# A change to a kernel

A Trainium2 kernel in raw Bass. Each change is traced through the code before it is run; then its result is given, and at the end why.

## The inputs

The reference program's inputs, by name, type and shape:

~~~text
x: float32 [16, 128, 256]
ctx_768: float32 [16, 128, 192]
mask_BxS_bk0: bool [16, 128]
g_xattn: float32 [1]
g_ffn: float32 [1]
L0_xattn_Wq: float32 [256, 256]
L0_xattn_Wkv: float32 [512, 192]
L0_ffn_w_router: float32 [256, 8]
L0_ffn_fc1_w: float32 [8, 256, 512]
L0_ffn_fc2_w: float32 [8, 256, 256]
L0_ffn_gate_w: float32 [256, 512]
L0_ffn_up_w: float32 [256, 512]
L0_ffn_down_w: float32 [512, 256]
~~~

## The kernel

This version passes the check below. Parts that the changes do not touch are left out, as marked.

~~~python
from contextlib import ExitStack
import numpy as np
import concourse.bass as bass
from concourse import mybir
ALU = mybir.AluOpType
ACT = mybir.ActivationFunctionType
F32 = mybir.dt.float32
F32R = mybir.dt.float32r
BF16 = mybir.dt.bfloat16
I32 = mybir.dt.int32
U32 = mybir.dt.uint32
U8 = mybir.dt.uint8
AX_X = mybir.AxisListType.X
P = 128
HEADS = 16
HD = 16
PIECES = 6
VW = HD + 1
NV = 96
Q_SLOTS = [(0, 0), (1, 1), (2, 2), (3, 0), (4, 1), (5, 0)]
K_SLOTS = [(0, 0), (1, 0), (2, 0), (3, 1), (4, 1), (5, 2)]
TURN = 8
CLAMPED = "the tables are clamped to this range on the chip"
HEAD = 5
EPS = 1e-5
TWO_ONES = float(np.array([0x3F803F80], np.uint32).view(np.float32)[0])
class Group:
    def __init__(self, i, c):
        self.i, self.c = i, c
        self.par = c % 2
    def n(self, k, d=0, plus=0):
        const = k * (self.c + d) + plus
        return const if isinstance(self.i, int) else self.i * (2 * k) + const
    def turns(self, k, d=0):
        const = k * ((self.c + d) // 2 + 1)
        return const if isinstance(self.i, int) else self.i * k + const
class Tile:
    def __init__(self, i, c):
        self.i, self.c = i, c
    def n(self, plus=0):
        return self.c + plus if isinstance(self.i, int) else self.i * TURN + (self.c + plus)
    def laps(self, d, more=0):
        const = 16 * ((self.c + d) // 4 + more)
        return const if isinstance(self.i, int) else self.i * (4 * TURN) + const
    def since(self, first):
        return not isinstance(self.i, int) or self.c >= first
def build_program(nc, x, ctx_t, mask, gates, wq, wk, wv, w_router, fc1, fc2, gate_w, up_w, down_w, out):
    T, D = x.shape
    B = T // P
    G = B // 2
    TG = 2 * P
    KC = ctx_t.shape[0]
    E = w_router.shape[2]
    FI = fc1.shape[2] // 2
    ISH = gate_w.shape[2]
    R = T + P
    NULL_ROW = E * R
    NT = (2 * T + E * (P - 1)) // P
    ROW = D + 2
    CH = 4
    NCH = B // CH
    NJ = ISH // P
    xs = nc.dram_tensor("dispatched", (NULL_ROW + P, ROW), F32, kind="Internal").ap()
    ys = nc.dram_tensor("expert_rows", (2 * T, D), F32, kind="Internal").ap()
# ... lines 65 to 67 left out
    with ExitStack() as es:
        start = {}
        def sb(name, shape, dt=F32):
            start[name] = (nc.sbuf_base + 31) // 32 * 32
            return es.enter_context(nc.sbuf_tensor(name, shape, dt))
        def over(name, place, shape, words=0):
            return nc.alloc_sbuf_tensor_at(name, shape, F32R, offset=start[place] + 4 * words)
        def sem(name):
            return es.enter_context(nc.semaphore(name))
# ... lines 77 to 88 left out
        gate_s = sb("gate_s", [P, 2, ISH])
        up_s = sb("up_s", [P, 2, ISH])
        down_s = sb("down_s", [P, NJ, D])
        x_all = sb("x_all", [P, B, D])
        xt_all = sb("xt_all", [P, 2, T])
# ... lines 94 to 109 left out
        before = sb("before", [P, P], BF16)
# ... lines 111 to 176 left out
        gate_hi, gate_lo = over("gate_hi", "work", [P, 2, ISH]), over("gate_lo", "gate_s", [P, 2, ISH])
        up_hi, up_lo = over("up_hi", "work", [P, 2, ISH], 2 * ISH), over("up_lo", "up_s", [P, 2, ISH])
        down_hi, down_lo = over("down_hi", "work", [P, NJ, D], 4 * ISH), over("down_lo", "down_s", [P, NJ, D])
        xt_hi = over("xt_hi", "hid_0", [P, 4, CH * P])
        xt_lo = over("xt_lo", "xt_all", [P, 2, T])
        hid_hi = over("hid_hi", "stacks", [P, NJ, CH * P], 4096)
        hid_lo = over("hid_lo", "stacks", [P, NJ, CH * P], 4096 + NJ * CH * P)
        sil_sh = sig_0[:, :, :]
# ... lines 185 to 200 left out
        ps = es.enter_context(nc.psum_tensor("ps", [P, 8, 512], F32))
# ... lines 202 to 210 left out
        sums = [ps[:, 4 + t, 0:D] for t in range(CH)]
# ... lines 212 to 222 left out
        S = {n: sem(n) for n in names}
# ... lines 224 to 240 left out
        x2t_done, xt_ok, xt_out, router_done, lg_read = (S["x2t_done"], S["xt_ok"], S["xt_out"], S["router_done"],
                                                         S["lg_read"])
# ... lines 243 to 248 left out
        gu_done, sil_ok, hid_ok, down_done, base_ok = (S["gu_done"], S["sil_ok"], S["hid_ok"], S["down_done"],
                                                       S["base_ok"])
# ... lines 251 to 253 left out
        xst_done, xst_ok, h_done, silm_ok, act_ok = (S["xst_done"], S["xst_ok"], S["h_done"], S["silm_ok"],
                                                     S["act_ok"])
        actt_done, actt_ok, y_done, y_ok, dst_ok = (S["actt_done"], S["actt_ok"], S["y_done"], S["y_ok"],
                                                    S["dst_ok"])
        fhi_ok, flo_ok, high_ok, low_ok = S["fhi_ok"], S["flo_ok"], S["high_ok"], S["low_ok"]
        f2hi_ok, f2lo_ok, ahi_ok = S["f2hi_ok"], S["f2lo_ok"], S["ahi_ok"]
        xlo_ok, prod_ok, hhi_ok = S["xlo_ok"], S["prod_ok"], S["hhi_ok"]
        y_added, sig_ok, out_done = S["y_added"], S["sig_ok"], S["out_done"]
        def held(eng, value):
            return value if isinstance(value, int) else eng.to_reg(value)
        def attention_steps(eng, body):
            def step(i, c):
                body(Group(i, c), now=0 <= c < G, soon=-1 <= c < G - 1, later=c < G - 2, past=c >= 1)
            step(0, -2)
            step(0, -1)
            step(0, 0)
            with eng.Fori(0, (G - 4) // 2) as i:
                step(i, 1)
                step(i, 2)
            for c in range(G - 3, G + 1):
                step(0, c)
        def expert_steps(eng, body, load=None):
            def run(i, c, n):
                values = load(i, c, n) if load else None
                for r in range(n):
                    body(Tile(i, c + r), *([values[r]] if load else []))
            turns = (NT - HEAD) // TURN
            run(0, 0, HEAD)
            with eng.Fori(0, turns) as i:
                run(i, HEAD, TURN)
            run(0, HEAD + TURN * turns, NT - HEAD - TURN * turns)
# ... lines 285 to 289 left out
            def load_k(g, par, count):
                if g.c >= 1:
                    old = held(sp, g.n(4))
                    sp.wait_ge(small_in, 32)
                    sp.wait_ge(st_done, old)
                for piece, ready in ((0, k1_ok), (1, k2_ok), (2, k3_ok)):
                    sp.wait_ge(ready, count)
                    for s, p in K_SLOTS:
                        if p == piece:
                            sp.dma_start(k_st[HD * s:HD * s + HD, par].rearrange("p h t -> p (h t)"),
                                         k_pc[:, p, :]).then_inc(kst[par], 16)
# ... lines 301 to 358 left out
            def first_rows(i, c, n):
                at = base_i[0:1, c:c + n] if isinstance(i, int) else base_i[0:1, bass.ds(i * TURN + c, n)]
                return nc.values_load_multi_w_load_instructions(
                    at, engines=[mybir.EngineType.SP], min_val=0, max_val=NULL_ROW, skip_runtime_bounds_check_because=CLAMPED)[1]
            def load_tile(t, row):
                r = t.c % 4
                if t.since(4):
                    sp.wait_ge(xst_done, t.n(-3))
                    sp.wait_ge(dst_ok, t.n(-3))
                sp.dma_start(xs_in[:, r, :], xs[bass.ds(row, P), :]).then_inc(tile_in[r], 16)
# ... lines 369 to 388 left out
        def _(pool):
# ... lines 390 to 408 left out
            nc.gpsimd.memset(zrow[:, :], 0.0).then_inc(zero_row_ok, 1)
            pool.wait_ge(zero_row_ok, 1)
            nc.gpsimd.dma_start(xs[NULL_ROW:NULL_ROW + P, :], zrow[:, :]).then_inc(scat[1], 16)
            def low_of_fc1(e):
                w = fc1_s[:, 2 * e:2 * e + 2, :]
                pool.wait_ge(fhi_ok, e + 1)
                nc.gpsimd.tensor_tensor(fc1_lo[:, 2 * e:2 * e + 2, :], w, fc1_hi[:, 2 * e:2 * e + 2, :].bitcast(F32),
                                        ALU.subtract).then_inc(flo_ok, 1)
            def third_of_k(g, count):
                pool.wait_ge(k2_ok, count)
                if g.c >= 0:
                    pool.wait_ge(kst[g.par], g.turns(96))
                nc.gpsimd.tensor_tensor(k_pc[:, 2, :], k_rest[:, :], k_pc[:, 1, :], ALU.subtract).then_inc(k3_ok, 1)
            pool.wait_ge(ln1_var, 1)
            nc.gpsimd.tensor_tensor(rs1[:, 0:2], ve1[:, 0:2], mhalf[:, 0:2], ALU.pow).then_inc(rs1_ok, 1)
            def body(g, now, soon, later, past):
                pn = 1 - g.par
                if past:
                    pool.wait_ge(ln2_var, g.n(2))
                    nc.gpsimd.tensor_tensor(rs2[:, 1:2], ve2[:, 1:2], mhalf[:, 0:1], ALU.pow).then_inc(rs2_ok, 1)
                if g.c == -2:
                    third_of_k(g, 1)
                    pool.wait_ge(ln1_var, 2)
                    nc.gpsimd.tensor_tensor(rs1[:, 2:4], ve1[:, 2:4], mhalf[:, 2:4], ALU.pow).then_inc(rs1_ok, 1)
                if g.c >= 0 and soon:
# ... lines 434 to 437 left out
                if now:
                    pool.wait_ge(ln2_var, g.n(2, 0, 1))
                    nc.gpsimd.tensor_tensor(rs2[:, 0:1], ve2[:, 0:1], mhalf[:, 0:1], ALU.pow).then_inc(rs2_ok, 1)
                if past:
                    places, rows = held(pool, g.n(1)), held(pool, g.n(2))
                    pool.wait_ge(pool_link, 5)
                    pool.wait_ge(slots_ok, places)
                    pool.wait_ge(dup_ok, rows)
                    for m in range(4):
                        nc.gpsimd.indirect_dma_start(
                            xs, bass.IndirectOffsetOnAxis(slot_u[:, pn, m:m + 1], 0), row_s[:, pn, m, :], None,
                            bounds_check=NULL_ROW + P - 1, oob_is_err=False).then_inc(scat[pn], 16)
                if later:
                    pool.wait_ge(q2_ok, g.n(1, 3))
                    if g.c >= -1:
                        pool.wait_ge(qst[pn], g.turns(96, 1))
                    nc.gpsimd.tensor_tensor(q_pc[:, 2, :], q_rest[:, :], q_pc[:, 1, :],
                                            ALU.subtract).then_inc(q3_ok, 1)
                if g.c == -1:
                    pool.wait_ge(ln1_var, 3)
                    nc.gpsimd.tensor_tensor(rs1[:, 4:B], ve1[:, 4:B], mhalf[:, 4:B], ALU.pow).then_inc(rs1_ok, 1)
            attention_steps(pool, body)
            for e in range(3, E):
                low_of_fc1(e)
            def low_half(low, w, high):
                nc.gpsimd.tensor_tensor(low, w, high.bitcast(F32), ALU.subtract).then_inc(low_ok, 1)
            def scatter(t):
                r = t.c % 4
                tiles = held(pool, t.n(1))
                pool.wait_ge(pool_link, 5)
                pool.wait_ge(y_ok, tiles)
                pool.wait_ge(dst_ok, tiles)
                nc.gpsimd.indirect_dma_start(
                    ys, bass.IndirectOffsetOnAxis(dst_u[:, r:r + 1], 0), y_out[:, r, :], None,
                    bounds_check=2 * T - 1, oob_is_err=False).then_inc(ysc[r], 16)
                if isinstance(t.i, int):
                    if 1 <= t.c <= 3:
                        pool.wait_ge(down_done, 2 * CH)
                        pool.wait_ge(high_ok, t.c)
                        low, w, high = ((gate_lo, gate_s, gate_hi), (up_lo, up_s, up_hi),
                                        (down_lo, down_s, down_hi))[t.c - 1]
                        low_half(low[:, :, :], w[:, :, :], high[:, :, :])
                    for c in range(2, NCH) if t.c == 4 else ():
                        pool.wait_ge(high_ok, c + 2)
                        tokens = slice(CH * P * c, CH * P * (c + 1))
                        low_half(xt_lo[:, :, tokens], xt_all[:, :, tokens], xt_hi[:, 2 * c - 4:2 * c - 2, :])
            expert_steps(pool, scatter)
        @block.scalar
        def _(sa):
            sa.dma_start(wk_s[:, :, :, :], wk).then_inc(wk_in, 16)
            sa.dma_start(wq_s[:, :, :, :], wq).then_inc(wq_in, 16)
            def first_of_k(g, count, bank):
                sa.wait_ge(k_done, count)
                if g.c >= 0:
                    sa.wait_ge(kst[g.par], g.turns(96))
                nc.scalar.activation(k_pc[:, 0, :], ps[:, bank, :], ACT.Copy).then_inc(k1_ok, 1)
            def second_of_k(count):
                sa.wait_ge(kr_ok, count)
                nc.scalar.activation(k_pc[:, 1, :], k_rest[:, :], ACT.Copy).then_inc(k2_ok, 1)
            def high_of_fc1(e):
                sa.wait_ge(fc1_in, 16 * E)
                nc.scalar.activation(fc1_hi[:, 2 * e:2 * e + 2, :], fc1_s[:, 2 * e:2 * e + 2, :],
                                     ACT.Copy).then_inc(fhi_ok, 1)
            def gate_tanh(j):
                sa.wait_ge(gu_done, j + 1)
                if j >= 2:
                    sa.wait_ge(hid_ok, j - 1)
                nc.scalar.activation(sig_0[:, j % 2], ps[:, 5, :], ACT.Tanh, scale=0.5).then_inc(sig_ok, 1)
            def body(g, now, soon, later, past):
                pn = 1 - g.par
                def exp(j, h):
                    sa.wait_ge(st_done, g.n(4, 0, 2 * j + h + 1))
                    if not (isinstance(g.i, int) and g.c == 0):
                        sa.wait_ge(pv_done, g.n(4, -1, 2 * j + h + 1))
                    nc.scalar.activation(probs[:, 2 * j + h], ps_t, ACT.Exp, scale=HD ** -0.5).then_inc(probs_ok, 1)
                def max_rows(j, d):
# ... lines 514 to 519 left out
                    sa.wait_ge(maxt_done, count)
                    nc.scalar.activation(mx_t[:, j, :], ps_m, ACT.Copy).then_inc(maxt_ok, 1)
                    sa.wait_ge(small_in, 32)
                    sa.wait_ge(maxt_ok, count)
# ... lines 524 to 530 left out
                if soon:
# ... lines 532 to 537 left out
                    nc.scalar.activation(dst, ps[:, 5, :].rearrange("p (j h e) -> p j h e", j=2, h=HEADS),
                                         ACT.Copy).then_inc(v_ok, 1)
                if past:
                    sa.wait_ge(x2t_done, g.n(1))
                    sa.wait_ge(xt_out, g.n(16))
                    nc.scalar.activation(xt_grp[:, :, :], ps_x, ACT.Copy).then_inc(xt_ok, 1)
                if now:
                    exp(0, 0)
                if g.c >= 0 and soon:
                    second_of_k(g.n(1, 2))
                if past:
                    sa.wait_ge(xn2_ok, g.n(2))
                    nc.scalar.activation(row_s[:, pn, 3, 0:D], row_s[:, pn, 2, 0:D], ACT.Copy).then_inc(dup_ok, 1)
                if now:
                    exp(0, 1)
# ... lines 553 to 559 left out
                if later:
                    sa.wait_ge(xnt_done, g.n(1, 3))
                    if g.c >= -1:
                        sa.wait_ge(q_done, g.n(1, 2))
                    nc.scalar.activation(xn_t[:, :, :], ps_b, ACT.Copy).then_inc(xnt_ok, 1)
                if now:
                    exp(1, 0)
                    sa.wait_ge(xn2_ok, g.n(2, 0, 1))
                    nc.scalar.activation(row_s[:, g.par, 1, 0:D], row_s[:, g.par, 0, 0:D],
                                         ACT.Copy).then_inc(dup_ok, 1)
                if later:
                    sa.wait_ge(q_done, g.n(1, 3))
                    if g.c >= -1:
                        sa.wait_ge(qst[pn], g.turns(96, 1))
                    nc.scalar.activation(q_pc[:, 0, :], ps[:, 6, :], ACT.Copy).then_inc(q1_ok, 1)
                if g.c == G - 2:
                    gate_tanh(0)
# ... lines 577 to 580 left out
                if later:
                    sa.wait_ge(qr_ok, g.n(1, 3))
                    nc.scalar.activation(q_pc[:, 1, :], q_rest[:, :], ACT.Copy).then_inc(q2_ok, 1)
                if g.c == -2:
                    sa.wait_ge(gates_done, 1)
                    nc.scalar.activation(tg[:, :], ps_c[:, 0:2], ACT.Tanh).then_inc(tanh_ok, 1)
                if soon:
                    max_rows(0, 1)
                if g.c == G - 2:
                    gate_tanh(1)
                if g.c == G - 1:
                    for e in range(4):
                        high_of_fc1(e)
                    gate_tanh(3)
            attention_steps(sa, body)
            def gate_silu(c, j):
                sa.wait_ge(gu_done, c * NJ + j + 1)
                sa.wait_ge(hid_ok, c * NJ + j - 1)
                nc.scalar.activation(sil_sh[:, j % 2], ps[:, j % 2, :], ACT.Silu).then_inc(sil_ok, 1)
            gate_silu(1, 0)
            gate_silu(1, 1)
            sa.wait_ge(fc2_in, 16 * E)
            sa.wait_ge(table_ok, 1)
            sa.wait_ge(xt_out, 16 * (G + 1))
            sa.wait_ge(scat[0], 64 * (G // 2))
            sa.wait_ge(scat[1], 64 * (G // 2) + 16)
            for e in range(E):
                nc.scalar.activation(fc2_hi[:, 2 * e:2 * e + 2, :], fc2_s[:, 2 * e:2 * e + 2, :],
                                     ACT.Copy).then_inc(f2hi_ok, 1)
            gate_silu(1, 2)
            gate_silu(1, 3)
            def high_half(out, w):
                nc.scalar.activation(out, w, ACT.Copy).then_inc(high_ok, 1)
            def rows_in_halves(t, d):
                par = (t.c + d) % 2
                sa.wait_ge(xst_done, t.n(d + 1))
                if t.since(2 - d):
                    sa.wait_ge(h_done, t.n(d - 1))
                nc.scalar.activation(xs_hi[:, par],
                                     ps[:, par, 0:2 * P].rearrange("p (k t) -> p k t", k=2),
                                     ACT.Copy).then_inc(xst_ok, 1)
            def expert_silu(t, d):
                par = (t.c + d) % 2
                sa.wait_ge(h_done, t.n(d + 1))
                if t.since(2 - d):
                    sa.wait_ge(act_ok, t.n(d - 1))
                nc.scalar.activation(sil[:, par], ps[:, 2 + par, 0:FI], ACT.Silu).then_inc(silm_ok, 1)
            def expert_y(t, d):
                r = (t.c + d) % 4
                sa.wait_ge(y_done, t.n(d + 1))
                if t.since(4 - d):
                    sa.wait_ge(ysc[r], t.laps(d))
                nc.scalar.activation(y_out[:, r, :], ps[:, 5 + r % 2, 0:D], ACT.Copy,
                                     scale=wt[:, r:r + 1]).then_inc(y_ok, 1)
            def step(t):
                if t.c + 2 < NT:
                    rows_in_halves(t, 2)
                if t.c + 1 < NT:
                    expert_silu(t, 1)
                if t.since(1):
                    expert_y(t, -1)
                if isinstance(t.i, int):
                    if t.c < 3:
                        high_half((gate_hi, up_hi, down_hi)[t.c][:, :, :], (gate_s, up_s, down_s)[t.c][:, :, :])
                    elif t.c < 5:
                        if t.c == 3:
                            sa.wait_ge(xt_out, 16 * (G + 1))
                        high_half(xt_hi[:, 2 * t.c - 6:2 * t.c - 4, :],
                                  xt_all[:, :, CH * P * (t.c - 1):CH * P * t.c])
            rows_in_halves(Tile(0, 0), 0)
            rows_in_halves(Tile(0, 0), 1)
            expert_silu(Tile(0, 0), 0)
            expert_steps(sa, step)
            expert_y(Tile(0, NT), -1)
            with sa.Fori(2, NCH) as c:
                for j in range(NJ):
                    gate_silu(c, j)
                    sa.wait_ge(prod_ok, c * NJ + (j + 1 - 2 * NJ))
                    if j == 0:
                        sa.wait_ge(down_done, c * CH)
                    nc.scalar.activation(hid_hi[:, j, :], sil_sh[:, j % 2], ACT.Copy).then_inc(hhi_ok, 1)
        @block.vector
        def _(ve):
            links = [0]
            def link(ins):
                links[0] += 1
                ins.then_inc(dve_link, 1)
                ve.wait_ge(dve_link, links[0])
            def relink():
                if links[0]:
                    ve.wait_ge(dve_link, links[0])
                    ve.sem_clear(dve_link)
                    links[0] = 0
# ... lines 674 to 676 left out
            def stats(b0, b1):
                for b in range(b0, b1):
                    nc.vector.bn_stats(st1[:, b, :], x_all[:, b, :]).then_inc(dve_link, 1)
                links[0] += b1 - b0
                ve.wait_ge(dve_link, links[0])
                for b in range(b0, b1):
                    nc.vector.bn_aggr(mv1[:, b, :], st1[:, b, :]).then_inc(dve_link, 1)
                links[0] += b1 - b0
                ve.wait_ge(dve_link, links[0])
                nc.vector.tensor_scalar(ve1[:, b0:b1], mv1[:, b0:b1, 1], EPS, None, ALU.add).then_inc(ln1_var, 1)
            def first_norm():
                ve.wait_ge(x_in0, 16)
                stats(0, 2)
                ve.wait_ge(small_in, 32)
                link(nc.vector.tensor_copy(mask_f[:, :], mask_u[:, :].bitcast(U8)))
                ve.wait_ge(rs1_ok, 1)
                link(nc.vector.tensor_tensor(rm1[:, 0:2], rs1[:, 0:2], mask_f[:, 0:2], ALU.mult))
            def rest_of_k(g, count, bank):
                ve.wait_ge(k1_ok, count)
                if g.c >= 0:
                    ve.wait_ge(k3_ok, g.n(1, 1))
                nc.vector.tensor_tensor(k_rest[:, :], ps[:, bank, :], k_pc[:, 0, :], ALU.subtract).then_inc(kr_ok, 1)
            def gated(j):
                ve.wait_ge(sig_ok, j + 1)
                link(nc.vector.scalar_tensor_tensor(sig_0[:, j % 2], sig_0[:, j % 2], 1.0, ps[:, 5, :],
                                                    ALU.add, ALU.mult))
                nc.vector.scalar_tensor_tensor(hid_0[:, j, :], sig_0[:, j % 2], 0.5, ps[:, 6, :],
                                               ALU.mult, ALU.mult).then_inc(hid_ok, 1)
            def norm1(g):
                b = g.n(2, 2)
                for j in range(2):
                    at = b + j
                    if isinstance(at, int):
                        src, mean, rstd = x_all[:, at, :], mv1[:, at, 0:1], rm1[:, at:at + 1]
                    else:
                        src = x_all[:, bass.ds(at, 1), :].rearrange("p a d -> p (a d)")
                        mean = mv1[:, bass.ds(at, 1), 0:1].rearrange("p a d -> p (a d)")
                        rstd = rm1[:, bass.ds(at, 1)]
                    nc.vector.tensor_scalar(xn[:, j, :], src, mean, rstd, ALU.subtract, ALU.mult).then_inc(xn_ok, 1)
            def maxima(g, j, h, d=0):
                ve.wait_ge(s_done, g.n(4, d, 2 * j + h + 1))
                nc.vector.reduce_max(mx[:, 8 * h:8 * h + 8], ps_s, AX_X).then_inc(max_ok, 1)
            def pieces(g, j, d=0):
                ve.wait_ge(max_ok, g.n(4, d, 2 * j + 2))
                if not (isinstance(g.i, int) and g.c + d == 0 and j == 0):
                    ve.wait_ge(maxt_done, g.n(2, d, j))
                link(nc.vector.tensor_scalar(mx_pc[:, 0, :], mx[:, :], -1.0, None, ALU.mult))
                link(nc.vector.scalar_tensor_tensor(mx_rest[:, :], mx[:, :], -1.0, mx_pc[:, 0, :],
                                                    ALU.mult, ALU.subtract))
                link(nc.vector.tensor_copy(mx_pc[:, 1, :], mx_rest[:, :]))
                nc.vector.tensor_tensor(mx_pc[:, 2, :], mx_rest[:, :], mx_pc[:, 1, :],
                                        ALU.subtract).then_inc(pieces_ok, 1)
# ... lines 729 to 743 left out
            def norm2(g, j, d=0):
                par = (g.c + d) % 2
                ve.wait_ge(rs2_ok, g.n(2, d, j + 1))
                if j == 0 and g.c + d >= 1:
                    ve.wait_ge(scat[par], g.turns(64, d - 2) + 16 * par)
                b = g.n(2, d, j)
                xb = x_all[:, b, :] if isinstance(b, int) else x_all[:, bass.ds(b, 1), :].rearrange("p a d -> p (a d)")
                nc.vector.tensor_scalar(row_s[:, par, 2 * j, 0:D], xb, mv2[:, j, 0:1], rs2[:, j:j + 1],
                                        ALU.subtract, ALU.mult).then_inc(xn2_ok, 1)
# ... lines 753 to 865 left out
            def sum_and_add(c, at, banks):
                for t in range(CH):
                    ve.wait_ge(down_done, c * CH + t + 1 if c >= 1 else (t | 1) + 1)
                    xb = x_all[:, at + t, :] if isinstance(at, int) else x_all[:, bass.ds(at + t, 1), :].rearrange(
                        "p a d -> p (a d)")
                    nc.vector.scalar_tensor_tensor(xb, banks[t], tg[:, 1:2], xb, ALU.mult, ALU.add
                                                   ).then_inc(base_ok, 1)
            def times(c, j):
                ve.wait_ge(sil_ok, j + 1)
                nc.vector.tensor_tensor(hid_1[:, j, :], ps[:, 2 + j % 2, :], sil_sh[:, j % 2], ALU.mult
                                        ).then_inc(hid_ok, 1)
# ... lines 877 to 900 left out
            link(nc.vector.tensor_scalar(eid_i[:, :], eid_f[:, :], float(E - 1), None, ALU.min))
            nc.vector.tensor_scalar(base_i[:, :], base_g[:, :], float(NULL_ROW), None, ALU.min).then_inc(table_ok, 1)
            sum_and_add(0, 0, sums_0)
            times(1, 1)
# ... lines 905 to 910 left out
            def expert_rows(t, d):
                par = (t.c + d) % 2
                ve.wait_ge(xst_ok, t.n(d + 1))
                if t.since(2 - d):
                    ve.wait_ge(h_done, t.n(d - 1))
                nc.vector.tensor_tensor(xs_lo[:, par],
                                        ps[:, par, 0:2 * P].rearrange("p (k t) -> p k t", k=2), xs_hi[:, par].bitcast(F32),
                                        ALU.subtract).then_inc(xlo_ok, 1)
            def expert_dst(t, d):
                r = (t.c + d) % 4
                ve.wait_ge(tile_in[r], t.laps(d, 1))
                if t.since(4 - d):
                    ve.wait_ge(ysc[r], t.laps(d))
                nc.vector.tensor_copy(wt[:, r:r + 1], xs_in[:, r, D + 1:D + 2])
                nc.vector.tensor_scalar(dst_u[:, r:r + 1], xs_in[:, r, D:D + 1], -1.0, float(2 * T),
                                        ALU.mult, ALU.add).then_inc(dst_ok, 1)
            def expert_act(t, d):
                par = (t.c + d) % 2
                ve.wait_ge(silm_ok, t.n(d + 1))
                if t.since(2 - d):
                    ve.wait_ge(actt_done, t.n(d - 1))
                nc.vector.tensor_tensor(act[:, par], ps[:, 2 + par, FI:2 * FI], sil[:, par], ALU.mult
                                        ).then_inc(act_ok, 1)
            def expert_actt(t):
                par = t.c % 2
                ve.wait_ge(actt_done, t.n(1))
                if t.since(2):
                    ve.wait_ge(y_done, t.n(-1))
                whole = ps[:, 4, 0:2 * P].rearrange("p (k t) -> p k t", k=2)
                nc.vector.tensor_copy(act_hi[:, par], whole).then_inc(ahi_ok, 1)
                ve.wait_ge(ahi_ok, t.n(1))
                nc.vector.tensor_tensor(act_lo[:, par], whole, act_hi[:, par].bitcast(F32),
                                        ALU.subtract).then_inc(actt_ok, 1)
            def step(t):
                if t.c + 2 < NT:
                    expert_rows(t, 2)
                if t.c + 1 < NT:
                    expert_act(t, 1)
                    expert_dst(t, 1)
                expert_actt(t)
# ... lines 951 to 953 left out
            sum_and_add(1, CH, sums)
            expert_act(Tile(0, 0), 0)
            expert_steps(ve, step)
            def add_rows(c):
                ve.wait_ge(y_got[c % 2], 32 * (c // 2 + 1))
                if c < NCH - 1:
                    ve.wait_ge(base_ok, CH * (c + 1))
                xc = x_all[:, CH * c:CH * c + CH, :]
                link(nc.vector.tensor_tensor(xc, xc, y_in[c % 2][:, 0], ALU.add))
                nc.vector.tensor_tensor(xc, xc, y_in[c % 2][:, 1], ALU.add).then_inc(y_added, 1)
            def product(c, j):
                ve.wait_ge(sil_ok, (c - 1) * NJ + j + 1)
                nc.vector.tensor_tensor(sil_sh[:, j % 2], ps[:, 2 + j % 2, :], sil_sh[:, j % 2], ALU.mult
                                        ).then_inc(prod_ok, 1)
            for c in range(2, NCH):
                for j in range(NJ):
                    product(c, j)
                    ve.wait_ge(hhi_ok, (c - 2) * NJ + j + 1)
                    nc.vector.tensor_tensor(hid_lo[:, j, :], sil_sh[:, j % 2], hid_hi[:, j, :].bitcast(F32),
                                            ALU.subtract).then_inc(hid_ok, 1)
                    if j == 1:
                        add_rows(2 * c - 4)
                add_rows(2 * c - 3)
                if c == NCH - 1:
                    ve.wait_ge(y_added, NCH)
                sum_and_add(c, c * CH, sums)
        @block.tensor
        def _(pe):
            def gate_up_1(j):
                if j == 0:
                    pe.wait_ge(xt_out, 16 * 5)
                if j >= 2:
                    pe.wait_ge(hid_ok, NJ + j - 1)
                for w, bank in ((gate_s, j % 2), (up_s, 2 + j % 2)):
                    for k in range(2):
                        last = nc.tensor.matmul(ps[:, bank, :], w[:, k, P * j:P * j + P],
                                                xt_all[:, k, CH * P:2 * CH * P], start=k == 0, stop=k == 1)
                last.then_inc(gu_done, 1)
            def body(g, now, soon, later, past):
                pn = 1 - g.par
                def keys(bank, par, count):
                    for c in range(2):
                        for k in range(2):
                            last = nc.tensor.matmul(ps[:, bank, TG * c:TG * c + TG], wk_s[:, k, c, :],
                                                    ctx_s[:, par, k, :], start=k == 0, stop=k == 1)
                        if c == 0:
                            yield
                    last.then_inc(k_done, 1)
                    yield
                def keys_now(*at):
                    for _ in keys(*at):
                        pass
                def values_proj():
                    if g.c == -1:
                        pe.wait_ge(wv_in, 16)
                        pe.wait_ge(kr_ok, 1)
                    if now:
                        pe.wait_ge(v_ok, g.n(1, 1))
                    for j in range(2):
                        for k in range(2):
                            last = nc.tensor.matmul(ps[:, 5, D * j:D * j + D], ctx_s[:, pn, k, P * j:P * j + P],
                                                    wv_s[:, k, :], start=k == 0, stop=k == 1)
                    last.then_inc(v_done, 1)
                def gate_up_0(j):
                    if j == 0:
                        pe.wait_ge(ffn_in, 48)
                        pe.wait_ge(xt_out, 16 * 3)
                        pe.wait_ge(v_ok, G)
                        pe.wait_ge(kr_ok, G)
                    else:
                        pe.wait_ge(hid_ok, j)
                    for w, bank in ((gate_s, 5), (up_s, 6)):
                        for k in range(2):
                            last = nc.tensor.matmul(ps[:, bank, :], w[:, k, P * j:P * j + P], xt_all[:, k, 0:CH * P],
                                                    start=k == 0, stop=k == 1)
                    last.then_inc(gu_done, 1)
                def scores(j, h, d=0):
                    par = (g.c + d) % 2
                    if not (isinstance(g.i, int) and g.c + d == 0 and j == 0 and h == 0):
                        pe.wait_ge(max_ok, g.n(4, d, 2 * j + h))
                    for n in range(8):
                        at = (slice(0, 96), par, 8 * h + n, slice(P * j, P * j + P))
                        last = nc.tensor.matmul(ps_s[:, n, :], q_st[at], k_st[at], start=True, stop=True)
                    last.then_inc(s_done, 1)
                def scores_t(j, h):
                    if h == 0:
                        pe.wait_ge(rows_in[j], g.n(16, 1))
                    if not (isinstance(g.i, int) and g.c == 0 and j == 0 and h == 0):
                        pe.wait_ge(probs_ok, g.n(4, 0, 2 * j + h))
                    for n in range(8):
                        at = (slice(0, 99), g.par, 8 * h + n, slice(P * j, P * j + P))
                        last = nc.tensor.matmul(ps_t[:, n, :], k_st[at], q_st[at], start=True, stop=True)
                    last.then_inc(st_done, 1)
# ... lines 1047 to 1059 left out
                def max_rows(j, d, bank_read):
                    ready, read = held(pe, g.n(2, d, j + 1)), held(pe, g.n(1))
                    pe.wait_ge(const_ok, 9)
                    if g.c == -1:
                        pe.wait_ge(tanh_ok, 1)
                    if past:
                        pe.wait_ge(bank_read, read)
                    pe.wait_ge(pieces_ok, ready)
                    nc.tensor.matmul(ps_m, mx_pc[:, :, :].rearrange("p c h -> p (c h)"), ident_b[:, :],
                                     is_transpose=True, start=True, stop=True).then_inc(maxt_done, 1)
# ... lines 1070 to 1180 left out
            for j in range(1, NJ):
                gate_up_1(j)
                if j == 1:
                    pe.wait_ge(hid_ok, NJ)
                    for t in range(CH):
                        for i in range(NJ):
                            last = nc.tensor.matmul(sums_0[t], hid_0[:, i, P * t:P * t + P], down_s[:, i, :],
                                                    start=i == 0, stop=i == NJ - 1)
                        last.then_inc(down_done, 1)
            def expert_x(t, d):
                r = (t.c + d) % 4
                pe.wait_ge(tile_in[r], t.laps(d, 1))
                if t.since(2 - d):
                    pe.wait_ge(xlo_ok, t.n(d - 1))
                for k in range(2):
                    last = nc.tensor.matmul(ps[:, r % 2, P * k:P * k + P], xs_in[:, r, P * k:P * k + P], ident[:, :],
                                            is_transpose=True, start=True, stop=True)
                last.then_inc(xst_done, 1)
            def experts_of(i, c, n):
                first = max(c - 1, 0)
                count = n + 2 if not isinstance(i, int) else min(c + n + 1, NT) - first
                at = eid_i[0:1, first:first + count] if isinstance(i, int) else eid_i[0:1, bass.ds(i * TURN + first, count)]
                e = list(nc.values_load_multi_w_load_instructions(
                    at, engines=[mybir.EngineType.PE], min_val=0, max_val=E - 1, skip_runtime_bounds_check_because=CLAMPED)[1])
                if c == 0:
                    e = [None] + e
                e.append(None)
                return [e[r:r + 3] for r in range(n)]
            pe.wait_ge(table_ok, 1)
            first_ids = experts_of(0, 0, HEAD)
            pe.wait_ge(base_ok, CH)
            for i in range(NJ):
                pe.wait_ge(hid_ok, NJ + i + 1)
                if i == NJ - 1:
                    expert_x(Tile(0, 0), 0)
                    expert_x(Tile(0, 0), 1)
                for t in range(CH):
                    last = nc.tensor.matmul(sums[t], hid_1[:, i, P * t:P * t + P], down_s[:, i, :],
                                            start=i == 0, stop=i == NJ - 1)
                    if i == NJ - 1:
                        last.then_inc(down_done, 1)
            def products(out, high, low, x_high, x_low, first, last):
                for n, (a, b) in enumerate(((high, x_high), (high, x_low), (low, x_high))):
                    ins = nc.tensor.matmul(out, a, b, start=first and n == 0,
                                           stop=last and n == 2)
                return ins
            def shared(c):
                def gate_up(j):
                    if j >= 2:
                        pe.wait_ge(prod_ok, c * NJ + (j - 1 - 2 * NJ))
                    for high, low, bank in ((gate_hi, gate_lo, j % 2), (up_hi, up_lo, 2 + j % 2)):
                        for k in range(2):
                            cols = slice(P * j, P * j + P)
                            x_high = xt_hi[:, bass.ds(c * 2 + (k - 4), 1), :].rearrange("p a t -> p (a t)")
                            last = products(ps[:, bank, :], high[:, k, cols], low[:, k, cols], x_high,
                                            xt_lo[:, k, bass.ds(c * (CH * P), CH * P)], k == 0, k == 1)
                    last.then_inc(gu_done, 1)
                def down(j):
                    pe.wait_ge(hid_ok, c * NJ + j + 1)
                    if j == 0:
                        pe.wait_ge(base_ok, c * CH)
                    for t in range(CH):
                        rows = slice(P * t, P * t + P)
                        last = products(sums[t], hid_hi[:, j, rows], hid_lo[:, j, rows], down_hi[:, j, :],
                                        down_lo[:, j, :], j == 0, j == NJ - 1)
                        if j == NJ - 1:
                            last.then_inc(down_done, 1)
                gate_up(0)
                gate_up(1)
                for j in range(NJ):
                    if j + 2 < NJ:
                        gate_up(j + 2)
                    down(j)
            pe.wait_ge(xt_out, 16 * (G + 1))
            pe.wait_ge(fc1_in, 16 * E)
            pe.wait_ge(fc2_in, 16 * E)
            pe.wait_ge(flo_ok, E)
            pe.wait_ge(f2lo_ok, E)
            def expert_h(t, d, e):
                par = (t.c + d) % 2
                pe.wait_ge(xlo_ok, t.n(d + 1))
                if t.since(2 - d):
                    pe.wait_ge(act_ok, t.n(d - 1))
                for k in range(2):
                    w_high = fc1_hi[:, bass.ds(e * 2 + k, 1), :].rearrange("p a n -> p (a n)")
                    w_low = fc1_lo[:, bass.ds(e * 2 + k, 1), :].rearrange("p a n -> p (a n)")
                    last = products(ps[:, 2 + par, :], xs_hi[:, par, k, :], xs_lo[:, par, k, :], w_high, w_low,
                                    k == 0, k == 1)
                last.then_inc(h_done, 1)
            def expert_at(t, d):
                pe.wait_ge(act_ok, t.n(d + 1))
                if t.since(1 - d):
                    pe.wait_ge(actt_ok, t.n(d))
                for k in range(2):
                    last = nc.tensor.matmul(ps[:, 4, P * k:P * k + P], act[:, (t.c + d) % 2, P * k:P * k + P], ident[:, :],
                                            is_transpose=True, start=True, stop=True)
                last.then_inc(actt_done, 1)
            def expert_y(t, d, e):
                par = (t.c + d) % 2
                pe.wait_ge(actt_ok, t.n(d + 1))
                if t.since(2 - d):
                    pe.wait_ge(y_ok, t.n(d - 1))
                for k in range(2):
                    w_high = fc2_hi[:, bass.ds(e * 2 + k, 1), :].rearrange("p a n -> p (a n)")
                    w_low = fc2_lo[:, bass.ds(e * 2 + k, 1), :].rearrange("p a n -> p (a n)")
                    last = products(ps[:, 5 + par, 0:D], act_hi[:, par, k, :], act_lo[:, par, k, :], w_high, w_low,
                                    k == 0, k == 1)
                last.then_inc(y_done, 1)
            final = [None]
            def step(t, e):
                if t.c == 0:
                    expert_h(t, 0, e[1])
                    pe.wait_ge(base_ok, 2 * CH)
                else:
                    expert_at(t, -1)
                if t.c + 2 < NT:
                    expert_x(t, 2)
                if t.c + 1 < NT:
                    expert_h(t, 1, e[2])
                if t.since(1):
                    expert_y(t, -1, e[0])
                final[0] = e[1]
            expert_steps(pe, step, lambda i, c, n: first_ids if c == 0 else experts_of(i, c, n))
            expert_at(Tile(0, NT), -1)
            expert_y(Tile(0, NT), -1, final[0])
            pe.wait_ge(low_ok, 5)
            pe.wait_ge(y_ok, NT)
            with pe.Fori(2, NCH) as c:
                shared(c)
def kernel(x, ctx_768, mask_BxS_bk0, g_xattn, g_ffn, L0_xattn_Wq, L0_xattn_Wkv, L0_ffn_w_router,
           L0_ffn_fc1_w, L0_ffn_fc2_w, L0_ffn_gate_w, L0_ffn_up_w, L0_ffn_down_w):
    import numpy as np
    import concourse.bacc as bacc
    from concourse.bass_utils import run_bass_kernel_spmd
    def tiles(w, p):
        w = np.asarray(w)
        w = w.reshape(*w.shape[:-2], w.shape[-2] // p, p, w.shape[-1])
        return np.moveaxis(w, -2, 0)
    x = np.asarray(x)
    ctx_768 = np.asarray(ctx_768)
    batch, seq, d = x.shape
    cy = ctx_768.shape[2]
    kc = cy // 2
    w_q, w_kv = np.asarray(L0_xattn_Wq), np.asarray(L0_xattn_Wkv)
    fc1, fc2 = tiles(L0_ffn_fc1_w, 128), tiles(L0_ffn_fc2_w, 128)
    arrays = {
        "x": x.reshape(batch * seq, d),
        "ctx_t": ctx_768.reshape(batch * seq, 2, kc).transpose(2, 1, 0),
        "mask": np.ascontiguousarray(np.asarray(mask_BxS_bk0).T).view(np.uint32),
        "gates": np.stack([np.asarray(g_xattn), np.asarray(g_ffn)], axis=1),
        "wq": w_q.reshape(8, 2, 16, 2, 128).transpose(4, 3, 1, 2, 0).reshape(128, 2, 2, 128),
        "wk": w_kv[:d].reshape(8, 2, 16, 2, kc).transpose(4, 3, 1, 2, 0).reshape(kc, 2, 2, 128),
        "wv": w_kv[d:].reshape(d, 2, kc).transpose(2, 1, 0),
        "w_router": tiles(L0_ffn_w_router, 128),
        "fc1": fc1.reshape(128, -1, fc1.shape[-1]),
        "fc2": fc2.reshape(128, -1, fc2.shape[-1]),
        "gate_w": tiles(L0_ffn_gate_w, 128),
        "up_w": tiles(L0_ffn_up_w, 128),
        "down_w": tiles(L0_ffn_down_w, 128),
    }
    arrays = {f"in_{n}": np.ascontiguousarray(a) for n, a in arrays.items()}
    nc = bacc.Bacc("TRN2", target_bir_lowering=False, num_devices=1)
    args = [nc.dram_tensor(n, a.shape, mybir.dt.from_np(a.dtype), kind="ExternalInput").ap()
            for n, a in arrays.items()]
    out = nc.dram_tensor("out", (batch * seq, d), F32, kind="ExternalOutput").ap()
    build_program(nc, *args, out)
    r = run_bass_kernel_spmd(nc, [arrays], core_ids=[0])
    return r.results[0]["out"].reshape(batch, seq, d)
~~~

## The check

Each version is built for the chip and then run in the instruction-level simulator with its race detector on. The run must end, and the outputs must be finite and agree with the reference within bounds. A version can fail by a data race, a semaphore race, a deadlock, NaN or inf, wrong values, a read of memory that it has not written, or a refusal by the build. The simulator fills memory that was never written with NaN and refuses most reads of bytes that still belong to an earlier tile.

## Change 1, to the kernel above

~~~diff
--- before.py
+++ after.py
@@ -470,17 +470,18 @@
                 nc.gpsimd.indirect_dma_start(
                     ys, bass.IndirectOffsetOnAxis(dst_u[:, r:r + 1], 0), y_out[:, r, :], None,
                     bounds_check=2 * T - 1, oob_is_err=False).then_inc(ysc[r], 16)
-                if isinstance(t.i, int):
-                    if 1 <= t.c <= 3:
-                        pool.wait_ge(down_done, 2 * CH)
-                        pool.wait_ge(high_ok, t.c)
-                        low, w, high = ((gate_lo, gate_s, gate_hi), (up_lo, up_s, up_hi),
-                                        (down_lo, down_s, down_hi))[t.c - 1]
-                        low_half(low[:, :, :], w[:, :, :], high[:, :, :])
-                    for c in range(2, NCH) if t.c == 4 else ():
-                        pool.wait_ge(high_ok, c + 2)
-                        tokens = slice(CH * P * c, CH * P * (c + 1))
-                        low_half(xt_lo[:, :, tokens], xt_all[:, :, tokens], xt_hi[:, 2 * c - 4:2 * c - 2, :])
+                if isinstance(t.i, int) and t.c in (1, 3):
+                    c = 2 + t.c // 2
+                    tokens = slice(CH * P * c, CH * P * (c + 1))
+                    pool.wait_ge(high_ok, c + 2)
+                    low_half(xt_lo[:, :, tokens], xt_all[:, :, tokens], xt_hi[:, 2 * c - 4:2 * c - 2, :])
+            for n, (low, w, high) in enumerate(((gate_lo, gate_s, gate_hi), (up_lo, up_s, up_hi),
+                                                (down_lo, down_s, down_hi))):
+                pool.wait_ge(gu_done, 2 * NJ)
+                if n == 2:
+                    pool.wait_ge(down_done, 2 * CH)
+                pool.wait_ge(high_ok, n + 1)
+                low_half(low[:, :, :], w[:, :, :], high[:, :, :])
             expert_steps(pool, scatter)
         @block.scalar
         def _(sa):
@@ -593,12 +594,14 @@
                         high_of_fc1(e)
                     gate_tanh(3)
             attention_steps(sa, body)
-            def gate_silu(c, j):
+            def gate_silu(c, j, bank):
                 sa.wait_ge(gu_done, c * NJ + j + 1)
                 sa.wait_ge(hid_ok, c * NJ + j - 1)
-                nc.scalar.activation(sil_sh[:, j % 2], ps[:, j % 2, :], ACT.Silu).then_inc(sil_ok, 1)
-            gate_silu(1, 0)
-            gate_silu(1, 1)
+                nc.scalar.activation(sil_sh[:, j % 2], ps[:, bank, :], ACT.Silu).then_inc(sil_ok, 1)
+            def high_half(out, w):
+                nc.scalar.activation(out, w, ACT.Copy).then_inc(high_ok, 1)
+            gate_silu(1, 0, 0)
+            gate_silu(1, 1, 1)
             sa.wait_ge(fc2_in, 16 * E)
             sa.wait_ge(table_ok, 1)
             sa.wait_ge(xt_out, 16 * (G + 1))
@@ -607,10 +610,11 @@
             for e in range(E):
                 nc.scalar.activation(fc2_hi[:, 2 * e:2 * e + 2, :], fc2_s[:, 2 * e:2 * e + 2, :],
                                      ACT.Copy).then_inc(f2hi_ok, 1)
-            gate_silu(1, 2)
-            gate_silu(1, 3)
-            def high_half(out, w):
-                nc.scalar.activation(out, w, ACT.Copy).then_inc(high_ok, 1)
+            high_half(gate_hi[:, :, :], gate_s[:, :, :])
+            gate_silu(1, 2, 0)
+            high_half(up_hi[:, :, :], up_s[:, :, :])
+            gate_silu(1, 3, 1)
+            high_half(down_hi[:, :, :], down_s[:, :, :])
             def rows_in_halves(t, d):
                 par = (t.c + d) % 2
                 sa.wait_ge(xst_done, t.n(d + 1))
@@ -639,14 +643,9 @@
                     expert_silu(t, 1)
                 if t.since(1):
                     expert_y(t, -1)
-                if isinstance(t.i, int):
-                    if t.c < 3:
-                        high_half((gate_hi, up_hi, down_hi)[t.c][:, :, :], (gate_s, up_s, down_s)[t.c][:, :, :])
-                    elif t.c < 5:
-                        if t.c == 3:
-                            sa.wait_ge(xt_out, 16 * (G + 1))
-                        high_half(xt_hi[:, 2 * t.c - 6:2 * t.c - 4, :],
-                                  xt_all[:, :, CH * P * (t.c - 1):CH * P * t.c])
+                if isinstance(t.i, int) and t.c in (0, 2):
+                    c = 2 + t.c // 2
+                    high_half(xt_hi[:, 2 * c - 4:2 * c - 2, :], xt_all[:, :, CH * P * c:CH * P * (c + 1)])
             rows_in_halves(Tile(0, 0), 0)
             rows_in_halves(Tile(0, 0), 1)
             expert_silu(Tile(0, 0), 0)
@@ -654,7 +653,7 @@
             expert_y(Tile(0, NT), -1)
             with sa.Fori(2, NCH) as c:
                 for j in range(NJ):
-                    gate_silu(c, j)
+                    gate_silu(c, j, (j + 1) % 2)
                     sa.wait_ge(prod_ok, c * NJ + (j + 1 - 2 * NJ))
                     if j == 0:
                         sa.wait_ge(down_done, c * CH)
@@ -963,7 +962,7 @@
                 nc.vector.tensor_tensor(xc, xc, y_in[c % 2][:, 1], ALU.add).then_inc(y_added, 1)
             def product(c, j):
                 ve.wait_ge(sil_ok, (c - 1) * NJ + j + 1)
-                nc.vector.tensor_tensor(sil_sh[:, j % 2], ps[:, 2 + j % 2, :], sil_sh[:, j % 2], ALU.mult
+                nc.vector.tensor_tensor(sil_sh[:, j % 2], ps[:, 2 + (j + 1) % 2, :], sil_sh[:, j % 2], ALU.mult
                                         ).then_inc(prod_ok, 1)
             for c in range(2, NCH):
                 for j in range(NJ):
@@ -1221,36 +1220,29 @@
                         last.then_inc(down_done, 1)
             def products(out, high, low, x_high, x_low, first, last):
                 for n, (a, b) in enumerate(((high, x_high), (high, x_low), (low, x_high))):
-                    ins = nc.tensor.matmul(out, a, b, start=first and n == 0,
-                                           stop=last and n == 2)
+                    ins = nc.tensor.matmul(out, a, b, start=first and n == 0, stop=last and n == 2)
                 return ins
-            def shared(c):
-                def gate_up(j):
-                    if j >= 2:
-                        pe.wait_ge(prod_ok, c * NJ + (j - 1 - 2 * NJ))
-                    for high, low, bank in ((gate_hi, gate_lo, j % 2), (up_hi, up_lo, 2 + j % 2)):
-                        for k in range(2):
-                            cols = slice(P * j, P * j + P)
-                            x_high = xt_hi[:, bass.ds(c * 2 + (k - 4), 1), :].rearrange("p a t -> p (a t)")
-                            last = products(ps[:, bank, :], high[:, k, cols], low[:, k, cols], x_high,
-                                            xt_lo[:, k, bass.ds(c * (CH * P), CH * P)], k == 0, k == 1)
-                    last.then_inc(gu_done, 1)
-                def down(j):
-                    pe.wait_ge(hid_ok, c * NJ + j + 1)
-                    if j == 0:
-                        pe.wait_ge(base_ok, c * CH)
-                    for t in range(CH):
-                        rows = slice(P * t, P * t + P)
-                        last = products(sums[t], hid_hi[:, j, rows], hid_lo[:, j, rows], down_hi[:, j, :],
-                                        down_lo[:, j, :], j == 0, j == NJ - 1)
-                        if j == NJ - 1:
-                            last.then_inc(down_done, 1)
-                gate_up(0)
-                gate_up(1)
-                for j in range(NJ):
-                    if j + 2 < NJ:
-                        gate_up(j + 2)
-                    down(j)
+            def gate_up(c, j):
+                if (c - 2) * NJ + j >= 2:
+                    pe.wait_ge(prod_ok, (c - 2) * NJ + j - 1)
+                b = (j + 1) % 2
+                for high, low, bank in ((gate_hi, gate_lo, b), (up_hi, up_lo, 2 + b)):
+                    for k in range(2):
+                        cols = slice(P * j, P * j + P)
+                        last = products(ps[:, bank, :], high[:, k, cols], low[:, k, cols], xt_hi[:, 2 * c - 4 + k, :],
+                                        xt_lo[:, k, CH * P * c:CH * P * (c + 1)], k == 0, k == 1)
+                last.then_inc(gu_done, 1)
+            def down(c, j):
+                pe.wait_ge(hid_ok, c * NJ + j + 1)
+                if j == 0:
+                    pe.wait_ge(base_ok, c * CH)
+                    pe.wait_ge(y_ok, NT)
+                for t in range(CH):
+                    rows = slice(P * t, P * t + P)
+                    last = products(sums[t], hid_hi[:, j, rows], hid_lo[:, j, rows], down_hi[:, j, :],
+                                    down_lo[:, j, :], j == 0, j == NJ - 1)
+                    if j == NJ - 1:
+                        last.then_inc(down_done, 1)
             pe.wait_ge(xt_out, 16 * (G + 1))
             pe.wait_ge(fc1_in, 16 * E)
             pe.wait_ge(fc2_in, 16 * E)
@@ -1297,16 +1289,24 @@
                     expert_x(t, 2)
                 if t.c + 1 < NT:
                     expert_h(t, 1, e[2])
+                if isinstance(t.i, int) and t.c == NT - 1:
+                    pe.wait_ge(low_ok, 5)
+                    pe.wait_ge(act_ok, NT - 1)
+                    gate_up(2, 0)
                 if t.since(1):
                     expert_y(t, -1, e[0])
                 final[0] = e[1]
             expert_steps(pe, step, lambda i, c, n: first_ids if c == 0 else experts_of(i, c, n))
             expert_at(Tile(0, NT), -1)
+            gate_up(2, 1)
             expert_y(Tile(0, NT), -1, final[0])
-            pe.wait_ge(low_ok, 5)
-            pe.wait_ge(y_ok, NT)
-            with pe.Fori(2, NCH) as c:
-                shared(c)
+            ahead = [(c, j) for c in range(2, NCH) for j in range(NJ)][2:] + [None, None]
+            for c in range(2, NCH):
+                for j in range(NJ):
+                    following = ahead.pop(0)
+                    if following:
+                        gate_up(*following)
+                    down(c, j)
 def kernel(x, ctx_768, mask_BxS_bk0, g_xattn, g_ffn, L0_xattn_Wq, L0_xattn_Wkv, L0_ffn_w_router,
            L0_ffn_fc1_w, L0_ffn_fc2_w, L0_ffn_gate_w, L0_ffn_up_w, L0_ffn_down_w):
     import numpy as np
~~~

### Trace

1. Hunks in order.
 - Pool scatter: the xt_lo subtractions move to tiles 1 and 3; those for gate, up and down move ahead of `expert_steps`, with a new wait on gu_done.
 - ACT: `gate_silu` takes a bank; `high_half` for gate_hi, up_hi, down_hi moves behind fc2_hi: gate_hi before the silu (1,2), up_hi before (1,3), down_hi after it; the xt_hi copies move to tiles 0 and 2, and one xt_out wait goes.
 - ACT loop for chunks 2 and up: bank `(j + 1) % 2`.
 - DVE `product`: bank `2 + (j + 1) % 2`.
 - PE: `gate_up` and `down` become static; waits on prod_ok, base_ok, y_ok.
 - PE experts: gate_up(2,0) inside tile NT-1, gate_up(2,1) after the last act transpose, then an unrolled lookahead loop.

2. Sizes. xt_hi has 4 slots at `2 * c - 4`, and low_ok must reach 5, so NCH = 4, B = 16, T = 2048, G = 8. `gate_tanh(3)` as the last of chunk 0 fits NJ = 4. NT = (4096 + 127E)//128 = 31 + E for a small E. With E = 8, NT = 39: head 0..4, four turns of 8 to 36, tail 37 and 38. NT-1 is even for every even E.

3. high_ok sequence. ACT gives gate 1, up 2, down 3, then tile 0 (c = 2) gives 4 and tile 2 (c = 3) gives 5. Pool: `n + 1` is 1, 2, 3; at tile 1, c = 2 + 0 and the wait is 4; at tile 3, c = 3 and the wait is 5. low_ok ends at 5. All increments of high_ok come from ACT in order, so each threshold names one copy.

4. In-place lows. Could PE still read gate_s or up_s when Pool overwrites them? The other readers are gate_up_0 and gate_up_1, four each, and `last.then_inc(gu_done, 1)` follows the up matmuls; `pool.wait_ge(gu_done, 2 * NJ)` = 8 covers both chunks, as PE completes matmuls in order. ACT's read is covered by high_ok. down_s is read by both down passes, with 4 + 4 increments; `pool.wait_ge(down_done, 2 * CH)` closes it. ACT's copies need loaded weights: PE waited `ffn_in, 48` before the gu_done counts that ACT has met.

5. Does Pool's new early blocking form a cycle? Its high_ok 3 needs ACT past gate_silu(1,3), which needs hid_ok 6 from DVE; down_done 8 needs PE waits table_ok, base_ok 4, hid_ok 8. None of the printed ones needs a scatter. ACT's y_out ring waits on ysc only from tile 4; those scatters follow once Pool is released. Pool at tile 1 needs high_ok 4 from ACT tile 0, at tile 3 high_ok 5 from ACT tile 2. No cycle.

6. Earlier writes of gate_hi, up_hi, down_hi into "work" (3072 words). Formerly gate_hi was written in tile 0 after `expert_silu`, so after h_done and thus after the down matmuls of chunk 1. Now fc2_in, table_ok, xt_out 16*(G+1), both scat waits and gu_done/hid_ok counts stand before it. Attention and the routing table are behind those. Whether another tensor such as hid_1 lies in "work" is in lines left out; this place stays open.

7. xt_hi over hid_0, now at tile 0. hid_0 is last read by the down matmuls of chunk 0. ACT has passed `sa.wait_ge(h_done, ...)` for tiles 0 and 1 by then, issued later on PE, whose matmuls complete in program order. The dropped xt_out wait is repeated by the one before fc2_hi. Pool's xt_lo at tokens 1024.. does not touch chunk 1, which gate_up_1 reads at 512..1023.

8. gate_up(2,0) at tile 38: b = 1, banks 1 and 3. Is bank 1 free? Its last user is tile 37's transpose, read by ACT (xst_ok) and DVE; expert_h(37) waited `xlo_ok` 38, and DVE waited xst_ok first. Bank 3 held h of tile 37, read by the silu and then by expert_act; `pe.wait_ge(act_ok, NT - 1)` = 38 covers both, since DVE waits silm_ok. Tile 38 uses banks 0 and 2, untouched. Operands: low_ok 5 implies high_ok 5, so all halves exist.

9. gate_up(2,1): b = 0, banks 0 and 2. Bank 0: xlo_ok 39 was waited in expert_h(38). Bank 2: expert_at(38) waits `act_ok, t.n(0)` = 39. Both are clear.

10. Consumers. For j = 0 ACT reads bank 1, DVE reads `2 + 1` = 3, matching PE; for j = 1, banks 0 and 2. NJ is even, so the alternation continues over chunks. ACT waits gu_done 9 for (2,0), the ninth increment. Could sil_sh or hid_hi in "stacks" be overwritten too early, now that gu_done 9 precedes the last expert work? ACT first runs expert_y(38), waiting y_done 39, so PE's expert reads are complete before any hid_hi write. sil_sh slot 0 needs hid_ok 7, the end of times(1,2).

11. Lookahead. Pairs in order after the first two: (2,2) before down(2,0), (2,3), (3,0) before down(2,2), (3,1), (3,2) before down(3,0), (3,3), None, None. Item n waits prod_ok n-1: n = 2 waits 1, n = 4 waits 3, n = 7 waits 6. Product n-2 is the increment n-1 and used the same banks; ACT's read precedes through sil_ok. Ordered.

12. Cycle check at the chunk boundary. gate_up(3,2) waits prod_ok 5 = product(3,0). DVE must first finish sum_and_add(2), needing down_done 12: down(2,3) was issued before gate_up(3,2). ACT's gate_silu(3,0) needs gu_done 13, given by gate_up(3,0), and hid_ok 11. hid_hi(3,0) waits down_done 12, so no read of chunk 2 is overtaken. down(3,0) waits base_ok 12 from the same sum_and_add. It moves on.

13. down(2,0) writes banks 4 to 7. Bank 4: actt_ok 39 waited in expert_y(38). Banks 5 and 6: `pe.wait_ge(y_ok, NT)`. Chunk 1's sums: base_ok 8. Accumulation over j in banks 4..7 is interleaved with gate_up groups only in banks 0..3. The Trainium skill says the first matmul's flag clears only its own bank in the quadrants written, so no partial sum is lost.

14. Operands: xt_hi[:, 2c-4+k, :] runs 0..3, xt_lo ends at 2048; moving width 512 fits one bank. Static slices replace the register ones with equal values. Pool touches SBUF only.

15. Weighing. Every printed bank, count and overlay closes. The riskiest new access is gate_up(2,0) into bank 3, closed by `pe.wait_ge(act_ok, NT - 1)`; the residual is the earlier write into "work", where a race would be the first failure if another live tensor sits there. The forecast is a pass.

Verdict before the run: it passes the check (chance of passing: 77 in 100).

### Result

The version passed the check.

## Why change 1 passed

A near version failed with a data race:

~~~text
PsumBankConflict: PSUM bank conflict (core 0): PE WRITE(ps) and the earlier Activation READ(ps) both use PSUM bank 1, partitions 0-31, and nothing orders them: the earlier instruction is Activation instruction #298 and engine PE is only synchronized with Activation instructions through #297.
Prior Instruction I-1605 : ACT Activation wait:S[hid_ok]>=R[Activation_tmp_1580] out=[dt.float32@sig_0_set:[[1024, 128], [1, 512]]] in=[dt.float32@ps_set+512:[[4096, 128], [1, 512]], 0, 1, 0] func=ActivationFunctionType.Silu  update:S[sil_ok]++1
[cut]
~~~

From that version to this one:

~~~diff
--- before.py
+++ after.py
@@ -1224,5 +1224,5 @@
                 return ins
             def gate_up(c, j):
-                if j >= 2:
+                if (c - 2) * NJ + j >= 2:
                     pe.wait_ge(prod_ok, (c - 2) * NJ + j - 1)
                 b = (j + 1) % 2
~~~

The easiest place to break is the chunk boundary in PE's new lookahead. The pairs run (2,2), (2,3), (3,0), so `gate_up(3,0)` is issued before `down(2,2)` and rewrites banks 1 and 3, last filled by `gate_up(2,2)`. The line `if (c - 2) * NJ + j >= 2:` makes it wait for prod_ok 3. That is product(2,2), which reads bank 3 and follows the Silu of bank 1 through sil_ok.

The near version had `if j >= 2:`, so (3,0) and (3,1) skipped the wait. PE then had only hid_ok 10 from `down(2,1)`, which through hhi_ok reaches ACT's copy for (2,1). The next ACT instruction is the Silu of (2,2). This fits the message: PE known through #297, Silu #298 reading `ps_set+512`, which is bank 1. The PE writer is not named; it is likely `gate_up(3,0)`.

The original kernel also had `if j >= 2:`. There the next chunk's `gate_up(0)` came after `down(3)`, whose hid_ok wait covered all four products.

The rule is in the message: accesses of two engines to one PSUM bank and the same partitions must be ordered. The Trainium skill calls such an overlap a hardware error on the chip.

The trace in hindsight. The forecast was right. Step 11 decided it: it numbered the pairs across both chunks and found that item n waits prod_ok n-1. Item 4, pair (3,0), therefore waits 3, exactly what the near version lacked. Step 2 took E = 8, which the input shapes give, and steps 8 to 10 and 13 used its NT = 39; bank parity at the last tile needs an even E. Step 6 rested on left-out lines about "work", and step 15 carried that doubt; the pass settles it for the checker's run only. Step 15 named bank 3 at the expert handover as riskiest, while the near fault was at the chunk boundary that steps 11 and 12 closed.

To carry over. When a per-chunk loop is flattened so that matmuls run ahead across the chunk boundary, recheck every guard written on the inner index. Each PSUM bank that PE reuses needs a wait that covers its last reader on another engine, directly or through another engine's wait, counted over the whole sequence.
